# A change to a kernel

A Trainium2 kernel in raw Bass. Each change is traced through the code before it is run; then its result is given, and at the end why.

## The inputs

From the reference program:

~~~python
kernel_name = 'mk_lm_tower_d1_tok_ids768_r4_78b94b'
~~~

The reference program's inputs, by name, type and shape:

~~~text
x: int32 [16, 128]
mask_BS_i1_0: int32 [16, 128]
L0_tok_word_emb: float32 [50257, 192]
L0_tok_pos_emb: float32 [512, 192]
L0_tok_type_emb: float32 [2, 192]
L0_tok_ln_gamma: float32 [192]
L0_tok_ln_beta: float32 [192]
L0_attn_w_qkv: float32 [576, 192]
L0_attn_w_proj: float32 [192, 192]
L0_attn_b_proj: float32 [192]
L0_ffn_Wsc: float32 [192, 4]
L0_ffn_bsc: float32 [4]
L0_ffn_W1c: float32 [4, 192, 768]
L0_ffn_b1c: float32 [4, 768]
L0_ffn_W2c: float32 [4, 768, 192]
L0_ffn_b2c: float32 [4, 192]
L0_ffn_Wsu: float32 [192, 4]
L0_ffn_bsu: float32 [4]
L0_ffn_W1u: float32 [4, 192, 768]
L0_ffn_b1u: float32 [4, 768]
L0_ffn_W2u: float32 [4, 768, 192]
L0_ffn_b2u: float32 [4, 192]
~~~

## The kernel

This version passes the check below. Parts that the changes do not touch are left out, as marked.

~~~python
from contextlib import ExitStack
import concourse.bass as bass
from concourse import mybir
F32 = mybir.dt.float32
F16 = mybir.dt.float16
BF16 = mybir.dt.bfloat16
I32 = mybir.dt.int32
ALU = mybir.AluOpType
ACT = mybir.ActivationFunctionType
AX = mybir.AxisListType.X
ds = bass.ds
P = 128
SEQS = 16
NT = SEQS
N = NT * P
D = 192
D2 = D - P
DX = 2 * P
# ... lines 19 to 21 left out
CH = HEADS // RG
QC = CH * P
F = 768
FC = F // P
E = 4
CAP = N // E
LAG = 6
TC = NT + E - 1
TU = (N - CAP) // P + E - 1
TT = TC + TU
EPS = 1e-5
XS = 2.0 ** 11
VS = 2.0 ** -3
UN = 1.0 / (XS * XS)
# ... lines 36 to 39 left out
LEVELS = 7
STEPS = 15
# ... lines 42 to 44 left out
def upto(engine, semaphore, count):
    if not isinstance(count, int) or count > 0:
        engine.wait_ge(semaphore, count)
def clip(count, most):
    return min(count, most) if isinstance(count, int) else count
# ... lines 50 to 56 stand in the diff
        def sem(name):
            return ctx.enter_context(nc.semaphore(name))
        ident = sb("ident", [P, P], F32)
        before = sb("before", [P, P], F16)
# ... lines 61 to 65 left out
        iota_s = sb("iota_s", [P, P], F32)
# ... lines 67 to 72 stand in the diff
        pos_sb = sb("pos_sb", [P, D], F32)
        ty = sb("ty", [P, 2, D], F32)
        gamma_sb = sb("gamma_sb", [P, D], F32)
# ... lines 76 to 82 stand in the diff
        w_hi = sb("w_hi", [P, AC], F16)
# ... lines 84 to 119 left out
        xn2 = sb("xn2", [P, 2, DX], F32)
        x2t = sb("x2t", [P, 2, P], F32)
        logits = sb("logits", [P, NT, 2 * E], F32)
        R2 = NT * 2
        top = sb("top", [P, R2], F32)
        lg = sb("lg", [P, R2, E], F32)
# ... lines 126 to 139 stand in the diff
        above = sb("above", [P, 2, NT, E * STEPS], F16)
# ... lines 141 to 144 left out
        n_over = sb("n_over", [P, E], F32)
# ... lines 146 to 167 stand in the diff
        oh_s = st[:, 0:N // 2].bitcast(F16).rearrange("p (t s) -> p t s", t=NT)
        at0 = N // 2 + 3 * F
        oh_t = st[:, at0:at0 + NT * TC].rearrange("p (i t) -> p i t", i=NT)
        oh_m = st[:, at0 + NT * TC:at0 + 2 * NT * TC].bitcast(F16).rearrange("p (i a t) -> p i a t", i=NT, a=2)
        inv = sb("inv", [P, 2, TC], F32)
        empty = sb("empty", [P, TC], F32)
        out_f = sb("out_f", [P, TC], F32)
        experts = sb("experts", [1, TT], I32)
        idx_in = sb("idx_in", [P, TT], I32)
# ... lines 177 to 179 left out
        bank = ctx.enter_context(nc.psum_tensor("bank", [P, 8, 512], F32))
        V_BANK, X2_BANK, T_BANK, Q_BANK = 4, 5, 6, 7
        s_ids, s_emb, s_small, s_wqkv, s_biases, s_b2 = sem("s_ids"), sem("s_emb"), sem("s_small"), sem("s_wqkv"), sem("s_biases"), sem("s_b2")
# ... lines 183 to 188 left out
        s_const, s_pconst, s_types, s_pt = sem("s_const"), sem("s_pconst"), sem("s_types"), sem("s_pt")
        s_bproj, s_add, s_e, s_zero = sem("s_bproj"), sem("s_add"), sem("s_e"), sem("s_zero")
# ... lines 191 to 194 left out
        s_mv = [sem(f"s_mv{n}") for n in range(3)]
# ... lines 196 to 202 stand in the diff
        s_max = [sem(f"s_max{r}") for r in range(RG)]
# ... lines 204 to 207 left out
        s_O, s_rd, s_att = sem("s_O"), sem("s_rd"), sem("s_att")
        s_xn2 = sem("s_xn2")
# ... lines 210 to 215 stand in the diff
        s_rkx, s_rank = sem("s_rkx"), sem("s_rank")
        s_w1 = sem("s_w1")
        s_XT, s_xhi, s_xlo = sem("s_XT"), sem("s_xhi"), sem("s_xlo")
# ... lines 219 to 225 stand in the diff
                body(i)
        at_step = {i: n for n, i in enumerate((-2, -1, 1, 3, 5, 7, 9, 11))}
        at_tile = {i: 2 * E + n for n, i in enumerate((8, 11, 12, 13, 14, 15, 16, 17))}
        def lookup(engine, found, first, n):
            got = nc.values_load_multi_w_load_instructions(
                experts[0:1, ds(first, n)], engines=[engine], min_val=0, max_val=2 * E - 1,
                skip_runtime_bounds_check_because="a count of E - 1 comparisons, plus 0 or E")[1]
            for m in range(n):
                found[first + m] = got[m]
        block = ctx.enter_context(nc.Block())
        @block.sync
        def _(sp):
            sp.dma_start(ids_sb[:, :], ids).then_inc(s_ids, 16)
            sp.dma_start(pos_sb[:, :], pos).then_inc(s_emb, 16)
            sp.dma_start(wide(ty[:, :, :]), type_emb.broadcast_to([P, 2 * D])).then_inc(s_emb, 16)
            sp.dma_start(types_sb[:, :], types).then_inc(s_emb, 16)
            sp.dma_start(bproj_sb[:, :], b_proj.broadcast_to([P, D])).then_inc(s_bproj, 16)
            sp.dma_start(gamma_sb[:, :], gamma.broadcast_to([P, D])).then_inc(s_small, 16)
            sp.dma_start(beta_sb[:, :], beta.broadcast_to([P, D])).then_inc(s_small, 16)
# ... lines 245 to 251 stand in the diff
                sp.dma_start(w1_f[:, x % 2, :], wexp[:, x * WE:x * WE + 2 * F]).then_inc(s_exp[x % 2], 16)
            def load_second(x):
                sp.dma_start(e_2[:, x, :], wexp[:, x * WE + 2 * F:(x + 1) * WE]).then_inc(s_exp2, 16)
            load_first(0)
            load_first(1)
            def body(i):
# ... lines 258 to 262 left out
                if within(n, NT):
                    sp.wait_ge(s_h2, n + 1)
                    upto(sp, s_out0, 16 * n)
                    sp.dma_start(out[ds(n * P, P), :], h2[:, n % 2, :]).then_inc(s_out0, 16)
# ... lines 267 to 277 left out
        def _(pool):
# ... lines 279 to 283 left out
            pool.affine_select(out=ident[:, :], in_=ident[:, :], compare_op=ALU.not_equal, fill=1.0,
                               base=0, pattern=[[-1, P]], channel_multiplier=1).then_inc(s_const, 1)
            pool.affine_select(out=before[:, :], in_=ones[:, :], compare_op=ALU.is_gt, fill=0.0,
                               base=0, pattern=[[1, P]], channel_multiplier=-1).then_inc(s_const, 1)
# ... lines 288 to 306 left out
            def first_norm(n):
                pool.wait_ge(s_rs, n + 2)
                upto(pool, s_T, n - 1)
                at = (n + 1) % 2
                for lo, to in ((0, 0), (P, D)):
                    pool.tensor_scalar(xn[:, n % 2, to:to + D - lo], h[:, n, lo:], mv[:, at, 1, 0:1], rstd[:, at, 1:2],
                                       ALU.subtract, ALU.mult).then_inc(s_xn, 1)
            def second_norm(n):
# ... lines 315 to 317 left out
                at = (n + LAG) % 2
                pool.tensor_scalar(xn2[:, n % 2, 0:D], h2[:, n % 2, :], mv[:, at, 2, 0:1], rstd[:, at, 2:3],
                                   ALU.subtract, ALU.mult).then_inc(s_xn2, 1)
            pool.wait_ge(s_ids, 16)
# ... lines 322 to 327 stand in the diff
                if within(i + 4, NT + LAG):
# ... lines 329 to 334 left out
                    second_norm(i - 2)
# ... lines 336 to 349 stand in the diff
                if g in (0, TC):
                    pool.wait_ge(s_route, 1 + (g == TC))
                upto(pool, s_XT, g - GB + 1)
                pool.indirect_dma_start(
                    out=xg[:, g % GB, :], out_offset=None, in_=xrows,
                    in_offset=bass.IndirectOffsetOnAxis(ap=idx_in[:, g:g + 1], axis=0)).then_inc(s_gather[g % GB], 16)
            def scatter(o):
                if o in (0, TC):
                    pool.wait_ge(s_route_out, 1 + (o == TC))
                if o == TC:
                    for n in range(YB):
                        pool.wait_ge(s_scatter[n], 16 * len(range(n, TC, YB)))
# ... lines 362 to 376 left out
        def _(act_e):
# ... lines 378 to 384 left out
            def piece_hi(n):
# ... lines 386 to 389 left out
                else:
                    upto(act_e, s_esplit, n - 1)
                    act_e.activation(masked[:, :], w1_f[:, x % 2, F:2 * F], ACT.Copy,
                                     scale=low_rows[:, :]).then_inc(s_ehi, 1)
            def queries(n):
                if within(n, NT):
                    act_e.wait_ge(s_Q, n + 1)
                    act_e.activation(q_sb[:, n % 2, :], bank[:, Q_BANK, 0:QC], ACT.Copy,
                                     scale=low_heads[:, :]).then_inc(s_q, 1)
# ... lines 399 to 406 left out
            def turned(n, r):
                if within(n, NT):
                    act_e.wait_ge(s_PT[r], n + 1)
                    upto(act_e, s_O, n)
                    act_e.activation(probs_t[:, r, :, :].rearrange("p c k -> p (c k)"),
                                     bank[:, r, 0:QC], ACT.Copy).then_inc(s_PTe[r], 1)
            def rows_hi(n):
                if within(n, NT + 3):
                    act_e.wait_ge(s_T, n + 1)
                    upto(act_e, s_VY, n)
                    lo, hi = (0 if within(n, NT) else DX), (2 * DX if within(n - 3, NT) else DX)
                    act_e.activation(t_hi[:, lo:hi], bank[:, T_BANK, lo:hi], ACT.Copy, scale=XS).then_inc(s_Thi, 1)
# ... lines 419 to 425 stand in the diff
                if within(n, NT):
                    act_e.wait_ge(s_O, n + 1)
                    upto(act_e, s_OB, n)
                    act_e.activation(o_t[:, :], bank[:, Q_BANK, 0:QC], ACT.Copy).then_inc(s_OT, 1)
# ... lines 430 to 432 left out
            def body(i):
# ... lines 434 to 443 left out
                halves_hi(i)
# ... lines 445 to 451 stand in the diff
            def expert_hi(t):
                act_e.wait_ge(s_XT, t + 1)
                upto(act_e, s_H[1], t - 1)
                act_e.activation(xg_hi[:, t % 2, :], bank[:, 4, 0:DX], ACT.Copy,
                                 scale=XS).then_inc(s_xhi, 1)
            found = {}
            act_e.wait_ge(s_route, 1)
            lookup(mybir.EngineType.Activation, found, 0, TC)
# ... lines 460 to 468 stand in the diff
                    piece_hi(at_tile[t])
                upto(act_e, s_Y, t - 1)
                for half in range(2):
                    act_e.wait_ge(s_H[half], t + 1)
                    for f in range(half * 3, half * 3 + 3):
                        ins = act_e.activation(
# ... lines 475 to 477 left out
                            scale=UN)
                    ins.then_inc(s_g[half], 1)
        @block.vector
        def _(dve):
            stt = dve.scalar_tensor_tensor
            dve.wait_ge(s_const, 5)
            dve.tensor_scalar(low_heads_i[:, :], low_heads_i[:, :], HD, None, ALU.bitwise_and).then_inc(s_r, 1)
            dve.wait_ge(s_r, 1)
            dve.memset(v_sb[:, :, :, HD:], 1.0).then_inc(s_v, 1)
            dve.wait_ge(s_v, 1)
# ... lines 488 to 494 stand in the diff
            dve.tensor_copy(types_f[:, :], types_sb[:, :]).then_inc(s_types, 1)
            dve.wait_ge(s_pt, 2)
            dve.wait_ge(s_types, 1)
            dve.wait_ge(s_zero, 3)
            def projection_bias():
                dve.wait_ge(s_bproj, 16)
                dve.memset(row_xs[:, :], XS).then_inc(s_bias, 1)
                dve.tensor_scalar(bias_f[:, 0, :], bproj_sb[:, :], VS / UN / XS, None, ALU.mult).then_inc(s_bias, 1)
# ... lines 503 to 505 left out
                dve.tensor_tensor(bias_f[:, 1, :], bias_f[:, 0, :], bias_h[:, 0, :], ALU.subtract).then_inc(s_bias, 1)
                dve.tensor_scalar(bias_m[:, 0, :], bias_h[:, 0, :], ident[:, 0:1], None, ALU.mult).then_inc(s_bias, 1)
# ... lines 508 to 581 left out
            def normalised(n):
                if within(n, NT):
                    dve.wait_ge(s_OB, n + 1)
                    o = bank[:, X2_BANK, 0:QC].rearrange("p (h e) -> p h e", h=HEADS)
                    dve.reciprocal(rden[:, :, :], o[:, :, HD:HD + 1]).then_inc(s_rd, 1)
                    dve.wait_ge(s_rd, n + 1)
                    upto(dve, s_T, n + 3)
                    for h0, at in ((0, 0), (P // HD, D)):
                        g = HEADS - h0
                        dve.tensor_tensor(att[:, at:at + g * HD].rearrange("p (h e) -> p h e", h=g),
                                          o[:, h0:HEADS, 0:HD], rden[:, h0:HEADS, :].broadcast_to([P, g, HD]),
                                          ALU.mult).then_inc(s_att, 1)
            def residual(n):
                if within(n, NT):
                    dve.wait_ge(s_VY, n + 4)
                    upto(dve, s_out0, 16 * (n - 1))
                    upto(dve, s_xn2, n - 1)
                    stt(out=h2[:, n % 2, :], in0=bank[:, V_BANK, D:2 * D], scalar=UN / VS,
# ... lines 600 to 606 stand in the diff
                if i in at_step:
                    piece_lo(at_step[i])
            def maxima(n, r):
                if within(n, NT):
                    dve.wait_ge(s_S[r], n + 1)
                    upto(dve, s_P[r], n)
                    dve.tensor_reduce(negmax[:, r, :], bank[:, r, 0:QC].rearrange("p (c k) -> p c k", c=CH),
                                      AX, ALU.max, negate=True).then_inc(s_max[r], 1)
# ... lines 615 to 618 left out
            def stats_of_h2(n):
                bn_stats(2, h2[:, n % 2, :], s_h2, n)
            def body(i):
                bn_aggr(2, i - 3, (i - 3 + LAG) % 2, s_xn2, i - 3 - 1)
                maxima(i, 3)
                logits_out(i - 5)
                maxima(i, 2)
                values_out(i)
                keys_out(i + 1)
                normalised(i - 1)
# ... lines 629 to 648 left out
            def own(*written):
                for ins in written:
# ... lines 651 to 690 stand in the diff
                    dve.tensor_tensor(late[:, 1, :, :], under[:, :, :], oh_r[:, :, 0, :], ALU.mult))
                own(dve.tensor_tensor(late[:, 2, :, :], late[:, 0, :, :], late[:, 1, :, :], ALU.add))
# ... lines 693 to 750 stand in the diff
                if level > 0:
                    dve.wait_ge(s_cnt, level)
                    own(stt(out=passed[:, old, :, 0:STEPS],
# ... lines 754 to 756 left out
                if level < LEVELS:
# ... lines 758 to 760 left out
                    dve.tensor_tensor(above[:, now, :, :].rearrange("p i (e m) -> p i e m", e=E),
                                      keys[:, :, :].unsqueeze(3).broadcast_to([P, NT, E, STEPS]),
                                      cand[:, now, :, :].unsqueeze(1).broadcast_to([P, NT, E, STEPS]),
                                      ALU.is_ge).then_inc(s_above, 1)
# ... lines 765 to 775 left out
            def rows_lo(t):
                dve.wait_ge(s_xhi, t + 1)
                stt(out=xg_lo[:, t % 2, :], in0=bank[:, 4, 0:DX], scalar=XS,
                    in1=xg_hi[:, t % 2, :], op0=ALU.mult, op1=ALU.subtract).then_inc(s_xlo, 1)
            def rows_out(o):
# ... lines 781 to 784 left out
                dve.tensor_tensor(yb[:, :], bank[:, 5, 0:D], wide(b2_sb[:, ds(found[o], 1), :]), ALU.add).then_inc(s_yb, 1)
# ... lines 786 to 788 left out
                dve.tensor_scalar(y[:, o % YB, :], yb[:, :], slot_scale[:, o:o + 1], None, ALU.mult).then_inc(s_y, 1)
            dve.wait_ge(s_b2, 16)
            found = {}
            dve.wait_ge(s_route, 1)
            lookup(mybir.EngineType.DVE, found, 0, TC)
            copy_w1(0)
# ... lines 795 to 803 stand in the diff
                    rows_lo(t + 1)
# ... lines 805 to 807 left out
                if t <= LEVELS:
                    thresholds(t)
# ... lines 810 to 821 stand in the diff
            pe.wait_ge(s_const, 5)
            def transposed(b, at, rows):
                pe.transpose(bank[:, b, at:at + P], rows[:, 0:P], ident[:, :])
# ... lines 825 to 871 left out
            def attended_t(n, first):
                if within(n, NT):
# ... lines 874 to 876 left out
                    pe.wait_ge(s_att, 2 * (n + 1))
                    ins = transposed(T_BANK, DX, att[:, :])
                    if not first or n + 3 >= NT:
                        ins.then_inc(s_T, 1)
            def second_t(n):
                if within(n, NT):
                    pe.wait_ge(s_xn2, n + 1)
                    upto(pe, s_x2t, n)
                    pe.wait_ge(s_att, 2 * clip(n + 3, NT))
                    ins = transposed(X2_BANK, 0, xn2[:, n % 2, :])
                    ins.then_inc(s_X2, 1)
            def weighted(n):
                if within(n, NT):
# ... lines 890 to 892 left out
                    pe.wait_ge(s_q, clip(n + 2, NT))
# ... lines 894 to 906 left out
            def queries_of(n):
                if within(n, NT):
                    upto(pe, s_OT, n - 1)
                    heads_of(0, Q_BANK, s_Q)
            def turned_back(n):
                if within(n, NT):
                    pe.wait_ge(s_OT, n + 1)
                    upto(pe, s_x2t, n - 2)
                    for c in range(CH):
                        ins = pe.transpose(bank[:, X2_BANK, c * P:(c + 1) * P], o_t[:, c * P:(c + 1) * P], ident[:, :])
                    ins.then_inc(s_OB, 1)
            def values_of(m):
# ... lines 919 to 925 stand in the diff
                                   ((x0h, hi), (x0h, lo), (x0l, hi), (x1h, mix), (x1l, mix)))
                    if within(m - 3, NT):
# ... lines 928 to 930 left out
                        hi, lo, mix = parts(2 * QC + D, D)
                        to = bank[:, V_BANK, D:2 * D]
                        pe.matmul(to, row_xs[:, :], bias_rows[:, :], start=True, stop=False)
# ... lines 934 to 947 stand in the diff
                values_of(i)
                embedded_t(i + 1, True)
                attended_t(i - 2, False)
                scores(i)
                second_t(i - 4)
                weighted(i - 1)
                keys_of(i + 1)
# ... lines 955 to 959 left out
            def counts(of, done):
                at = bank[:, 7, 0:(NT + 1) * E]
# ... lines 962 to 966 left out
                ins = pe.matmul(at, ones[:, :], of[:, NT:, :].broadcast_to([P, NT + 1, E]), start=False, stop=True)
                ins.then_inc(done, 1)
# ... lines 969 to 974 stand in the diff
                ins.then_inc(s_inv, 1)
            pe.wait_ge(s_ohx, 1)
            counts(ohx, s_pre)
# ... lines 978 to 980 left out
            pe.wait_ge(s_route, 1)
# ... lines 982 to 986 left out
            found = {}
            lookup(mybir.EngineType.PE, found, 0, TC)
# ... lines 989 to 997 stand in the diff
                    pe.wait_ge(s_above, t)
                    for n in range(NT):
                        ins = pe.matmul(bank[:, 6, 0:E * STEPS], ones[:, :], above[:, (t - 1) % 2, n, :],
                                        start=(n == 0), stop=(n == NT - 1))
                    ins.then_inc(s_cnt, 1)
                if t == LEVELS + 1:
                    pe.wait_ge(s_rkx, 1)
                    counts(rkx, s_rank)
# ... lines 1006 to 1012 stand in the diff
                    x0l, x1l = xg_lo[:, par, 0:P], xg_lo[:, par, P:DX]
# ... lines 1014 to 1022 left out
                if 0 <= t - 1:
# ... lines 1024 to 1026 left out
                    to = bank[:, 5, 0:D]
                    for c in range(FC):
                        ins = pe.matmul(to, act[:, 1 - par, c * P:(c + 1) * P],
# ... lines 1030 to 1037 stand in the diff
    from concourse import mybir as mb
    from concourse.bass_utils import run_bass_kernel_spmd as run
    a = {k: np.asarray(v) for k, v in inputs.items()}
    laid = {}
# ... lines 1042 to 1049 left out
    def halves(w):
        return np.stack([w[:P], np.concatenate([w[P:], w[P:]])])
    w = a["L0_attn_w_qkv"].T
    twice = [np.repeat(w[:, n * D:(n + 1) * D].reshape(D, HEADS, 1, HD), 2, axis=2).reshape(D, QC)
# ... lines 1054 to 1061 stand in the diff
        np.concatenate([*halves(w1[e]), w2[e].reshape(FC, P, D).transpose(1, 0, 2).reshape(P, FC * D)], axis=1)
        for e in range(2 * E)], axis=1)
    laid["b1"] = np.concatenate([a["L0_ffn_b1c"], a["L0_ffn_b1u"]]).reshape(2 * E, FC, P).transpose(2, 0, 1)
# ... lines 1065 to 1071 left out
    args.append(nc.dram_tensor("xrows", (N, DX), mb.dt.float32).ap())
# ... lines 1073 to 1076 left out
~~~

## The check

Each version is built for the chip and then run in the instruction-level simulator with its race detector on. The run must end, and the outputs must be finite and agree with the reference within bounds. A version can fail by a data race, a semaphore race, a deadlock, NaN or inf, wrong values, a read of memory that it has not written, or a refusal by the build. The simulator fills memory that was never written with NaN and refuses most reads of bytes that still belong to an earlier tile.

## Change 1, to the kernel above

~~~diff
--- before.py
+++ after.py
@@ -50,7 +50,7 @@
 def within(i, n):
     return not isinstance(i, int) or 0 <= i < n
 def build(nc, ids, types, word, pos, type_emb, gamma, beta, wqkvp, b_proj,
-          wr, br, wexp, b1, b2, xrows, out):
+          wr, wexp, b1, b2, xrows, out):
     with ExitStack() as ctx:
         def sb(name, shape, dt):
             return ctx.enter_context(nc.sbuf_tensor(name, shape, dt))
@@ -67,6 +67,8 @@
         iota_t = sb("iota_t", [P, TC], F32)
         token1 = sb("token1", [P, NT], F32)
         iota_m = sb("iota_m", [P, STEPS], F32)
+        ranked = sb("ranked", [P, E], F32)
+        iota_r = sb("iota_r", [P, NT], F32)
         ids_sb = sb("ids_sb", [P, NT], I32)
         types_sb = sb("types_sb", [P, NT], I32)
         types_f = sb("types_f", [P, NT], F32)
@@ -76,7 +78,6 @@
         beta_sb = sb("beta_sb", [P, D], F32)
         bproj_sb = sb("bproj_sb", [P, D], F32)
         wr_sb = sb("wr_sb", [P, 2, 2 * E], F32)
-        br_sb = sb("br_sb", [P, 2 * E], F32)
         b1_sb = sb("b1_sb", [P, 2 * E, FC], F32)
         b2_sb = sb("b2_sb", [P, 2 * E, D], F32)
         AC = 2 * QC + D + D
@@ -126,14 +127,14 @@
         ex = sb("ex", [P, R2, E], F32)
         den = sb("den", [P, R2], F32)
         rec = sb("rec", [P, R2], F32)
-        pr = sb("pr", [P, R2, E], F32)
+        ex_max = sb("ex_max", [P, R2], F32)
         pmax = sb("pmax", [P, R2], F32)
-        eq = sb("eq", [P, R2, E], F32)
-        seen = sb("seen", [P, 2, R2], F32)
         oh = sb("oh", [P, R2, E], F16)
         pm_rec = sb("pm_rec", [P, R2], F32)
         scale = sb("scale", [P, R2], F32)
-        pm_c = sb("pm_c", [P, NT], F32)
+        chosen = sb("chosen", [P, R2, E], F32)
+        first = sb("first", [P, R2], F32)
+        held = sb("held", [P, E, NT], F32)
         keys = sb("keys", [P, NT, E], F32)
         cand = sb("cand", [P, 2, E, STEPS], F32)
         passed = sb("passed", [P, 2, E, STEPS + 1], F32)
@@ -146,22 +147,18 @@
         late = sb("late", [P, 3, NT, E], F32)
         dropped = sb("dropped", [P, NT], F32)
         ohx = sb("ohx", [P, NT + 1, E], F16)
-        tot = sb("tot", [P, E], F32)
-        tiles_i = sb("tiles_i", [P, E], I32)
         ends = sb("ends", [P, 3, 2 * E], F32)
         ge = sb("ge", [P, TC, E - 1], F32)
         tile_e = sb("tile_e", [P, TC], F32)
         pos2 = sb("pos2", [P, NT, E], F32)
         pos3 = sb("pos3", [P, NT, E], F32)
-        slot = sb("slot", [P, NT], F32)
-        slot_i = sb("slot_i", [P, NT], I32)
+        slot_i = sb("slot_i", [P, 2, NT], I32)
         slot_hi = sb("slot_hi", [P, NT], I32)
         slot_lo = sb("slot_lo", [P, NT], I32)
-        slot_hf = sb("slot_hf", [P, NT], F32)
-        slot_lf = sb("slot_lf", [P, NT], F32)
         valid = sb("valid", [P, NT], F32)
         tokv = sb("tokv", [P, NT], F32)
         scv = sb("scv", [P, NT], F32)
+        scale_c = scale[:, :].rearrange("p (i r) -> p i r", r=2)[:, :, 0]
         st = stage
         bias_f = st[:, 2 * AC:2 * AC + 2 * D].rearrange("p (a d) -> p a d", a=2)
         bias_m = st[:, 2 * AC + 2 * D:2 * AC + 4 * D].rearrange("p (a d) -> p a d", a=2)
@@ -196,7 +193,7 @@
         s_ve, s_rs = sem("s_ve"), sem("s_rs")
         s_hg, s_h, s_bias, s_xn = sem("s_hg"), sem("s_h"), sem("s_bias"), sem("s_xn")
         s_T, s_Thi, s_Tlo = sem("s_T"), sem("s_Thi"), sem("s_Tlo")
-        s_Q, s_K, s_VY = sem("s_Q"), sem("s_K"), sem("s_VY")
+        s_Q, s_K, s_VY, s_R = sem("s_Q"), sem("s_K"), sem("s_VY"), sem("s_R")
         s_q, s_k = sem("s_q"), sem("s_k")
         s_v, s_h2 = sem("s_v"), sem("s_h2")
         s_S = [sem(f"s_S{r}") for r in range(RG)]
@@ -210,6 +207,8 @@
         s_X2, s_x2t, s_lg = sem("s_X2"), sem("s_x2t"), sem("s_lg")
         s_r = sem("s_r")
         s_ex = sem("s_ex")
+        s_top = sem("s_top")
+        s_shifted, s_pperm_in, s_pperm = sem("s_shifted"), sem("s_pperm_in"), sem("s_pperm")
         s_ohx, s_pre, s_perm, s_inv = sem("s_ohx"), sem("s_pre"), sem("s_perm"), sem("s_inv")
         s_route, s_route_out = sem("s_route"), sem("s_route_out")
         s_above, s_cnt = sem("s_above"), sem("s_cnt")
@@ -219,7 +218,7 @@
         s_H = [sem("s_H0"), sem("s_H1")]
         s_g = [sem("s_g0"), sem("s_g1")]
         s_Y, s_yb, s_y = sem("s_Y"), sem("s_yb"), sem("s_y")
-        N_CONST = 9
+        N_CONST = 11
         wide = lambda t: t.rearrange("p t d -> p (t d)")
         def each_step(body):
             for i in range(-9, NT + 9):
@@ -245,7 +244,6 @@
             sp.dma_start(st[:, 0:AC], wqkvp[0]).then_inc(s_wqkv, 16)
             sp.dma_start(st[:, AC:2 * AC], wqkvp[1]).then_inc(s_wqkv, 16)
             sp.dma_start(wr_sb[:, :, :], wr).then_inc(s_biases, 16)
-            sp.dma_start(br_sb[:, :], br.broadcast_to([P, 2 * E])).then_inc(s_biases, 16)
             sp.dma_start(b1_sb[:, :, :], b1).then_inc(s_biases, 16)
             def load_first(x):
                 upto(sp, s_esplit, 2 * (x - 1))
@@ -322,6 +320,11 @@
             word_rows(0)
             word_rows(1)
             word_rows(2)
+            for table, pattern, base, each in ((iota_s, [[1, P]], 0, 0), (iota_t, [[1, TC]], 0, 0),
+                                               (token1, [[P, NT]], 1, 1), (iota_m, [[1, STEPS]], 1, 0),
+                                               (ranked, [[-1, E]], E, 0), (iota_r, [[P, NT]], 0, 0)):
+                pool.iota(table[:, :], pattern=pattern, base=base, channel_multiplier=each,
+                          allow_small_or_imprecise_dtypes=True).then_inc(s_const, 1)
             pool.wait_ge(s_pt, 2)
             pool.wait_ge(s_zero, 3)
             def body(i):
@@ -336,14 +339,9 @@
                 if within(i + 6, NT):
                     embedding(i + 6)
             each_step(body)
-            pool.iota(iota_s[:, :], pattern=[[1, P]], base=0, channel_multiplier=0,
-                      allow_small_or_imprecise_dtypes=True).then_inc(s_const, 1)
-            pool.iota(iota_t[:, :], pattern=[[1, TC]], base=0, channel_multiplier=0,
-                      allow_small_or_imprecise_dtypes=True).then_inc(s_const, 1)
-            pool.iota(token1[:, :], pattern=[[P, NT]], base=1, channel_multiplier=1,
-                      allow_small_or_imprecise_dtypes=True).then_inc(s_const, 1)
-            pool.iota(iota_m[:, :], pattern=[[1, STEPS]], base=1, channel_multiplier=0,
-                      allow_small_or_imprecise_dtypes=True).then_inc(s_const, 1)
+            pool.wait_ge(s_pperm_in, 1)
+            pool.tensor_tensor(oh_m[:, :, 1, 0:TC], oh_t[:, :, 0:TC],
+                               scale_c.unsqueeze(2).broadcast_to([P, NT, TC]), ALU.mult).then_inc(s_pperm, 1)
             pool.wait_ge(s_x, 32 * NT)
             pool.wait_ge(s_out0, 16 * NT)
             def gather(g):
@@ -419,7 +417,7 @@
             def second_rows(n):
                 if within(n, NT):
                     act_e.wait_ge(s_X2, n + 1)
-                    upto(act_e, s_VY, n + 5)
+                    upto(act_e, s_R, n)
                     act_e.activation(x2t[:, :, :].rearrange("p a t -> p (a t)"), bank[:, X2_BANK, 0:DX],
                                      ACT.Copy).then_inc(s_x2t, 1)
             def attended(n):
@@ -445,7 +443,7 @@
                 rows_hi(i + 1)
                 second_rows(i - 4)
             each_step(body)
-            act_e.wait_ge(s_r, 3)
+            act_e.wait_ge(s_shifted, 1)
             act_e.activation(ex[:, :, :], lg[:, :, :], ACT.Exp).then_inc(s_ex, 1)
             act_e.activation(warm[:, :], ident[0:1, 0:1], ACT.Gelu).then_inc(s_warm, 1)
             act_e.wait_ge(s_warm, 2)
@@ -460,9 +458,9 @@
             expert_hi(0)
             for t in range(TT):
                 par = t % 2
-                if t == TC - 1:
+                if TC - 5 <= t < TC:
                     act_e.wait_ge(s_route, 2)
-                    lookup(mybir.EngineType.Activation, found, TC, TU)
+                    lookup(mybir.EngineType.Activation, found, TC + 3 * (t - TC + 5), 3)
                 if t + 1 < TT:
                     expert_hi(t + 1)
                 if t in at_tile:
@@ -488,7 +486,7 @@
             dve.tensor_scalar(low_heads[:, :], low_heads_i[:, :], UN * SCORE / HD, None, ALU.mult).then_inc(s_dconst, 1)
             dve.memset(mv[:, :, :, :].rearrange("p a m c -> p (a m c)"), 1.0).then_inc(s_zero, 1)
             for n in range(2):
-                dve.memset(xn2[:, n, D:DX], 0.0).then_inc(s_zero, 1)
+                dve.memset(xn2[:, n, D:DX], 1.0).then_inc(s_zero, 1)
             dve.wait_ge(s_emb, 16 * 3)
             dve.tensor_tensor(pos_sb[:, :], pos_sb[:, :], ty[:, 0, :], ALU.add).then_inc(s_pt, 1)
             dve.tensor_tensor(ty[:, 1, :], ty[:, 1, :], ty[:, 0, :], ALU.subtract).then_inc(s_pt, 1)
@@ -600,7 +598,7 @@
                         in1=h[:, n, :], op0=ALU.mult, op1=ALU.add).then_inc(s_h2, 1)
             def logits_out(n):
                 if within(n, NT):
-                    dve.wait_ge(s_VY, n + 6)
+                    dve.wait_ge(s_R, n + 1)
                     dve.tensor_copy(wide(logits[:, ds(n, 1), :]),
                                     bank[:, V_BANK, QC:QC + 2 * E]).then_inc(s_lg, 1)
             def halves_lo(i):
@@ -651,40 +649,38 @@
                     ins.then_inc(s_r, 1)
                 count[0] += len(written)
                 dve.wait_ge(s_r, count[0])
-            dve.wait_ge(s_lg, NT)
-            dve.wait_ge(s_biases, 16 * 3)
             by_router = logits[:, :, :].rearrange("p i (r e) -> p (i r) e", r=2)
             spread = lambda t, n: t.unsqueeze(2).broadcast_to([P, n, E])
-            own(dve.tensor_tensor(logits[:, :, :], logits[:, :, :],
-                                  br_sb[:, :].unsqueeze(1).broadcast_to([P, NT, 2 * E]), ALU.add))
-            dve.tensor_reduce(top[:, :], by_router, AX, ALU.max).then_inc(s_rd, 1)
-            dve.wait_ge(s_rd, NT + 1)
-            own(dve.tensor_tensor(lg[:, :, :], by_router, spread(top[:, :], R2), ALU.subtract))
-            dve.wait_ge(s_ex, 1)
-            own(dve.tensor_reduce(den[:, :], ex[:, :, :], AX, ALU.add))
-            own(dve.reciprocal(rec[:, :], den[:, :]))
-            own(dve.tensor_tensor(pr[:, :, :], ex[:, :, :], spread(rec[:, :], R2), ALU.mult))
-            own(dve.tensor_reduce(pmax[:, :], pr[:, :, :], AX, ALU.max))
+            in_order = lambda t, n: t.unsqueeze(1).broadcast_to([P, n, E])
             common = pmax[:, :].rearrange("p (i r) -> p i r", r=2)[:, :, 0]
-            own(dve.tensor_tensor(eq[:, :, :], pr[:, :, :], spread(pmax[:, :], R2), ALU.is_equal))
-            own(dve.tensor_copy(oh[:, :, 0], eq[:, :, 0]),
-                dve.tensor_tensor(oh[:, :, 1], eq[:, :, 1], eq[:, :, 0], ALU.is_gt),
-                dve.tensor_tensor(seen[:, 0, :], eq[:, :, 1], eq[:, :, 0], ALU.max),
-                dve.reciprocal(pm_rec[:, :], pmax[:, :]))
-            own(dve.tensor_tensor(oh[:, :, 2], eq[:, :, 2], seen[:, 0, :], ALU.is_gt),
-                dve.tensor_tensor(seen[:, 1, :], eq[:, :, 2], seen[:, 0, :], ALU.max),
-                dve.tensor_tensor(scale[:, :], pmax[:, :], pm_rec[:, :], ALU.mult))
-            own(dve.tensor_tensor(oh[:, :, 3], eq[:, :, 3], seen[:, 1, :], ALU.is_gt),
-                dve.memset(ohx[:, NT, :], 0.0),
+            oh_r = oh[:, :, :].rearrange("p (i r) e -> p i r e", r=2)
+            scale_r = scale[:, :].rearrange("p (i r) -> p i r", r=2)
+            chosen_c = chosen[:, :, :].rearrange("p (i r) e -> p i r e", r=2)[:, :, 0, :]
+            first_c = first[:, :].rearrange("p (i r) -> p i r", r=2)[:, :, 0]
+            own(dve.memset(ohx[:, NT, :], 0.0),
                 dve.memset(passed[:, 0, :, STEPS], 0.0),
                 dve.memset(ends[:, :, 0:E], 0.0))
             dve.wait_ge(s_const, N_CONST)
-            oh_r = oh[:, :, :].rearrange("p (i r) e -> p i r e", r=2)
-            scale_r = scale[:, :].rearrange("p (i r) -> p i r", r=2)
-            def route_in(u):
-                if u == 0:
-                    dve.tensor_copy(ohx[:, 0:NT, :], oh_r[:, :, 0, :]).then_inc(s_ohx, 1)
-                    return
+            dve.wait_ge(s_lg, NT)
+            own(dve.tensor_reduce(top[:, :], by_router, AX, ALU.max))
+            dve.tensor_tensor(lg[:, :, :], by_router, spread(top[:, :], R2), ALU.subtract).then_inc(s_shifted, 1)
+            dve.wait_ge(s_shifted, 1)
+            own(stt(out=chosen[:, :, :], in0=lg[:, :, :], scalar=0.0, in1=in_order(ranked[:, :], R2),
+                    op0=ALU.is_ge, op1=ALU.mult))
+            own(dve.tensor_reduce(first[:, :], chosen[:, :, :], AX, ALU.max))
+            dve.tensor_tensor(ohx[:, 0:NT, :], chosen_c, spread(first_c, NT), ALU.is_equal).then_inc(s_ohx, 1)
+            own(dve.tensor_tensor(oh[:, :, :], chosen[:, :, :], spread(first[:, :], R2), ALU.is_equal))
+            dve.wait_ge(s_ex, 1)
+            own(dve.tensor_reduce(den[:, :], ex[:, :, :], AX, ALU.add),
+                dve.tensor_reduce(ex_max[:, :], ex[:, :, :], AX, ALU.max))
+            def probabilities_1():
+                own(dve.reciprocal(rec[:, :], den[:, :]))
+            def probabilities_2():
+                own(dve.tensor_tensor(pmax[:, :], ex_max[:, :], rec[:, :], ALU.mult))
+                own(dve.reciprocal(pm_rec[:, :], pmax[:, :]))
+            def probabilities_3():
+                own(dve.tensor_tensor(scale[:, :], pmax[:, :], pm_rec[:, :], ALU.mult))
+            def route_in():
                 dve.wait_ge(s_rank, 1)
                 own(stt(out=late[:, 0, :, :], in0=bank[:, 7, 0:NT * E].rearrange("p (i e) -> p i e", e=E),
                         scalar=float(CAP), in1=rkx[:, 0:NT, :], op0=ALU.is_ge, op1=ALU.mult),
@@ -693,58 +689,72 @@
                 own(dve.tensor_reduce(dropped[:, :], late[:, 2, :, :], AX, ALU.add))
                 dve.tensor_tensor(ohx[:, 0:NT, :], oh_r[:, :, 1, :], spread(dropped[:, :], NT),
                                   ALU.mult).then_inc(s_ohx, 1)
-            def route_tiles(u):
-                n_t, t0 = (TC, 0) if u == 0 else (TU, TC)
-                dve.wait_ge(s_ohx, u + 1)
+            def route_kept():
+                dve.wait_ge(s_ohx, 2)
                 own(dve.tensor_reduce(valid[:, :], ohx[:, 0:NT, :], AX, ALU.add))
                 own(dve.tensor_tensor(tokv[:, :], token1[:, :], valid[:, :], ALU.mult),
-                    dve.tensor_tensor(scv[:, :], scale_r[:, :, u], valid[:, :], ALU.mult))
+                    dve.tensor_tensor(scv[:, :], scale_r[:, :, 1], valid[:, :], ALU.mult))
+            pre = bank[:, 7, 0:NT * E].rearrange("p (i e) -> p i e", e=E)
+            def route_ranks(u):
                 dve.wait_ge(s_pre, u + 1)
-                own(dve.tensor_scalar(tot[:, :], bank[:, 7, NT * E:(NT + 1) * E], float(P - 1), None, ALU.add))
-                own(dve.tensor_copy(tiles_i[:, :], tot[:, :]))
-                own(dve.tensor_scalar(tiles_i[:, :], tiles_i[:, :], 7, None, ALU.logical_shift_right))
-                own(dve.tensor_copy(ends[:, 0, E:], tiles_i[:, :]))
-                own(dve.tensor_tensor(ends[:, 1, E:], ends[:, 0, E:], ends[:, 0, E - 1:2 * E - 1], ALU.add))
+                own(dve.tensor_tensor(pos3[:, :, :], pre, ohx[:, 0:NT, :], ALU.mult),
+                    dve.tensor_tensor(held[:, :, :], bank[:, 7, NT * E:(NT + 1) * E].unsqueeze(2).broadcast_to([P, E, NT]),
+                                      iota_r[:, :].unsqueeze(1).broadcast_to([P, E, NT]), ALU.is_gt))
+                with nc.allow_low_precision(reason="sums of one whole number and zeros"):
+                    own(dve.tensor_reduce(ends[:, 0, E:], held[:, :, :], AX, ALU.add),
+                        dve.tensor_reduce(slot_i[:, 0, :], pos3[:, :, :], AX, ALU.add))
+                own(dve.tensor_tensor(ends[:, 1, E:], ends[:, 0, E:], ends[:, 0, E - 1:2 * E - 1], ALU.add),
+                    dve.tensor_scalar(slot_lo[:, :], slot_i[:, 0, :], P - 1, None, ALU.bitwise_and))
+            def route_tiles(u):
                 own(dve.tensor_tensor(ends[:, 2, E:], ends[:, 1, E:], ends[:, 1, E - 2:2 * E - 2], ALU.add))
-                pre = bank[:, 7, 0:NT * E].rearrange("p (i e) -> p i e", e=E)
+                own(stt(out=pos2[:, :, :], in0=in_order(ends[:, 2, E - 1:2 * E - 1], NT),
+                        scalar=float(P), in1=pre, op0=ALU.mult, op1=ALU.add))
+                own(dve.tensor_tensor(pos3[:, :, :], pos2[:, :, :], ohx[:, 0:NT, :], ALU.mult))
+                with nc.allow_low_precision(reason="sums of one whole number and zeros"):
+                    own(dve.tensor_reduce(slot_i[:, 1, :], pos3[:, :, :], AX, ALU.add))
+                own(dve.tensor_scalar(slot_hi[:, :], slot_i[:, 1, :], 7, None, ALU.logical_shift_right))
+            def route_experts(u):
+                n_t, t0 = (TC, 0) if u == 0 else (TU, TC)
                 own(dve.tensor_tensor(ge[:, 0:n_t, :], iota_t[:, 0:n_t].unsqueeze(2).broadcast_to([P, n_t, E - 1]),
-                                      ends[:, 2, E:2 * E - 1].unsqueeze(1).broadcast_to([P, n_t, E - 1]), ALU.is_ge),
-                    stt(out=pos2[:, :, :], in0=ends[:, 2, E - 1:2 * E - 1].unsqueeze(1).broadcast_to([P, NT, E]),
-                        scalar=float(P), in1=pre, op0=ALU.mult, op1=ALU.add))
-                own(dve.tensor_reduce(tile_e[:, 0:n_t], ge[:, 0:n_t, :], AX, ALU.add),
-                    dve.tensor_tensor(pos3[:, :, :], pos2[:, :, :], ohx[:, 0:NT, :], ALU.mult))
-                own(dve.tensor_scalar(experts[0:1, t0:t0 + n_t], tile_e[0:1, 0:n_t], float(E * u), None, ALU.add),
-                    dve.tensor_reduce(slot[:, :], pos3[:, :, :], AX, ALU.add))
-            def route_one_hots(u):
+                                      ends[:, 2, E:2 * E - 1].unsqueeze(1).broadcast_to([P, n_t, E - 1]), ALU.is_ge))
+                own(dve.tensor_reduce(tile_e[:, 0:n_t], ge[:, 0:n_t, :], AX, ALU.add))
+                own(dve.tensor_scalar(experts[0:1, t0:t0 + n_t], tile_e[0:1, 0:n_t], float(E * u), None, ALU.add))
+            def one_hot_hi(u):
                 n_t = TC if u == 0 else TU
-                own(dve.tensor_copy(slot_i[:, :], slot[:, :]))
-                own(dve.tensor_scalar(slot_hi[:, :], slot_i[:, :], 7, None, ALU.logical_shift_right),
-                    dve.tensor_scalar(slot_lo[:, :], slot_i[:, :], P - 1, None, ALU.bitwise_and))
-                own(dve.tensor_copy(slot_hf[:, :], slot_hi[:, :]),
-                    dve.tensor_copy(slot_lf[:, :], slot_lo[:, :]))
-                own(dve.tensor_tensor(oh_t[:, :, 0:n_t], slot_hf[:, :].unsqueeze(2).broadcast_to([P, NT, n_t]),
-                                      iota_t[:, 0:n_t].unsqueeze(1).broadcast_to([P, NT, n_t]), ALU.is_equal),
-                    dve.tensor_tensor(oh_s[:, :, :], slot_lf[:, :].unsqueeze(2).broadcast_to([P, NT, P]),
-                                      iota_s[:, :].unsqueeze(1).broadcast_to([P, NT, P]), ALU.is_equal))
-                for a, value in enumerate((tokv, scv)):
-                    ins = dve.tensor_tensor(oh_m[:, :, a, 0:n_t], oh_t[:, :, 0:n_t],
-                                            value[:, :].unsqueeze(2).broadcast_to([P, NT, n_t]), ALU.mult)
-                ins.then_inc(s_perm, 1)
+                ins = dve.tensor_tensor(oh_t[:, :, 0:n_t], slot_hi[:, :].unsqueeze(2).broadcast_to([P, NT, n_t]),
+                                        iota_t[:, 0:n_t].unsqueeze(1).broadcast_to([P, NT, n_t]), ALU.is_equal)
+                if u == 0:
+                    ins.then_inc(s_pperm_in, 1)
+                    dve.wait_ge(s_pperm_in, 1)
+                else:
+                    own(ins)
+            def one_hot_lo():
+                return dve.tensor_tensor(oh_s[:, :, :], slot_lo[:, :].unsqueeze(2).broadcast_to([P, NT, P]),
+                                         iota_s[:, :].unsqueeze(1).broadcast_to([P, NT, P]), ALU.is_equal)
+            def one_hot_of(a, value, n_t):
+                return dve.tensor_tensor(oh_m[:, :, a, 0:n_t], oh_t[:, :, 0:n_t],
+                                         value.unsqueeze(2).broadcast_to([P, NT, n_t]), ALU.mult)
             def route_out(u):
                 n_t, t0 = (TC, 0) if u == 0 else (TU, TC)
                 dve.wait_ge(s_inv, u + 1)
+                dve.tensor_scalar(idx_in[:, t0:t0 + n_t], bank[:, 7, 256:256 + n_t], -1.0, 0.0, ALU.add,
+                                  ALU.max).then_inc(s_route, 1)
                 own(dve.tensor_copy(inv[:, :, 0:n_t],
                                     bank[:, 7, 256:256 + 2 * n_t].rearrange("p (a t) -> p a t", a=2)))
-                dve.tensor_scalar(idx_in[:, t0:t0 + n_t], inv[:, 0, 0:n_t], -1.0, 0.0, ALU.add,
-                                  ALU.max).then_inc(s_route, 1)
                 own(dve.tensor_scalar(empty[:, 0:n_t], inv[:, 0, 0:n_t], 0.0, float(2 * N), ALU.is_equal, ALU.mult),
                     dve.tensor_copy(slot_scale[:, t0:t0 + n_t], inv[:, 1, 0:n_t]))
                 own(stt(out=out_f[:, 0:n_t], in0=inv[:, 0, 0:n_t], scalar=-1.0, in1=empty[:, 0:n_t],
                         op0=ALU.add, op1=ALU.add))
                 dve.tensor_copy(idx_out[:, t0:t0 + n_t], out_f[:, 0:n_t]).then_inc(s_route_out, 1)
-            route_in(0)
+            probabilities_1()
+            probabilities_2()
+            route_ranks(0)
             route_tiles(0)
-            route_one_hots(0)
+            probabilities_3()
+            one_hot_hi(0)
+            one_hot_of(0, token1[:, :], TC)
+            one_hot_lo().then_inc(s_perm, 1)
+            route_experts(0)
             route_out(0)
             def thresholds(level):
                 now, old = level % 2, (level - 1) % 2
@@ -795,9 +805,9 @@
             own(dve.tensor_tensor(keys[:, :, :], oh_r[:, :, 0, :], spread(common, NT), ALU.mult))
             rows_lo(0)
             for t in range(TT + 2):
-                if t == TC - 1:
+                if TC - 5 <= t < TC:
                     dve.wait_ge(s_route, 2)
-                    lookup(mybir.EngineType.DVE, found, TC, TU)
+                    lookup(mybir.EngineType.DVE, found, TC + 3 * (t - TC + 5), 3)
                 if 0 <= t - 2:
                     rows_out(t - 2)
                 if t + 1 < TT:
@@ -810,12 +820,18 @@
                 if t == LEVELS:
                     ranks_in()
                 if t == LEVELS + 1:
-                    route_in(1)
+                    route_in()
                 if t == LEVELS + 2:
+                    route_kept()
+                    route_ranks(1)
                     route_tiles(1)
+                    route_experts(1)
                 if t == LEVELS + 3:
-                    route_one_hots(1)
-                if t == LEVELS + 4:
+                    one_hot_hi(1)
+                    one_hot_of(0, tokv[:, :], TU)
+                    one_hot_of(1, scv[:, :], TU)
+                    one_hot_lo().then_inc(s_perm, 1)
+                if t == LEVELS + 5:
                     route_out(1)
         @block.tensor
         def _(pe):
@@ -919,7 +935,6 @@
                 if within(m, NT + 5):
                     upto(pe, s_v, clip(m, NT) + 1)
                     upto(pe, s_h2, clip(m - 3, NT))
-                    upto(pe, s_lg, m - 5)
                     if within(m, NT):
                         hi, lo, mix = parts(2 * QC, D)
                         ins = five(bank[:, V_BANK, 0:D],
@@ -934,14 +949,16 @@
                         for lhs, rhs in ((a0h, hi), (a0h, lo), (a0l, hi), (a1h, mix)):
                             pe.matmul(to, lhs, rhs, start=False, stop=False)
                         ins = pe.matmul(to, a1l, mix, start=False, stop=True)
+                    if within(m, NT + 3):
+                        ins.then_inc(s_VY, 1)
                     if within(m - 5, NT):
                         if m == 5:
-                            pe.wait_ge(s_biases, 16 * 3)
+                            pe.wait_ge(s_biases, 16 * 2)
                         pe.wait_ge(s_x2t, m - 4)
+                        upto(pe, s_lg, m - 5)
                         at = bank[:, V_BANK, QC:QC + 2 * E]
                         pe.matmul(at, x2t[:, 0, :], wr_sb[:, 0, :], start=True, stop=False)
-                        ins = pe.matmul(at, x2t[:, 1, :], wr_sb[:, 1, :], start=False, stop=True)
-                    ins.then_inc(s_VY, 1)
+                        pe.matmul(at, x2t[:, 1, :], wr_sb[:, 1, :], start=False, stop=True).then_inc(s_R, 1)
             def body(i):
                 turn(i - 1, 3)
                 turn(i - 1, 2)
@@ -969,6 +986,8 @@
             def invert(u):
                 n_t = TC if u == 0 else TU
                 pe.wait_ge(s_perm, u + 1)
+                if u == 0:
+                    pe.wait_ge(s_pperm, 1)
                 at = bank[:, 7, 256:256 + 2 * n_t].rearrange("p (a t) -> p a t", a=2)
                 for n in range(NT):
                     ins = pe.matmul(at, oh_s[:, n, :], oh_m[:, n, :, 0:n_t], start=(n == 0), stop=(n == NT - 1))
@@ -989,9 +1008,9 @@
             rows_t(0)
             for t in range(TT + 1):
                 par = t % 2
-                if t == TC - 1:
+                if TC - 5 <= t < TC:
                     pe.wait_ge(s_route, 2)
-                    lookup(mybir.EngineType.PE, found, TC, TU)
+                    lookup(mybir.EngineType.PE, found, TC + 3 * (t - TC + 5), 3)
                 if t + 1 < TT:
                     rows_t(t + 1)
                 if 1 <= t <= LEVELS:
@@ -1006,7 +1025,7 @@
                 if t == LEVELS + 2:
                     pe.wait_ge(s_ohx, 2)
                     counts(ohx, s_pre)
-                if t == LEVELS + 4:
+                if t == LEVELS + 5:
                     invert(1)
                 if t < TT:
                     x0h, x1h = xg_hi[:, par, 0:P], xg_hi[:, par, P:DX]
@@ -1030,8 +1049,7 @@
                                         wide(e_2[:, ds(found[o], 1), c * D:(c + 1) * D]),
                                         start=(c == 0), stop=(c == FC - 1))
                     ins.then_inc(s_Y, 1)
-_ORDER = ["ids", "types", "word", "pos", "type_emb", "gamma", "beta", "wqkvp", "b_proj", "wr", "br",
-          "wexp", "b1", "b2"]
+_ORDER = ["ids", "types", "word", "pos", "type_emb", "gamma", "beta", "wqkvp", "b_proj", "wr", "wexp", "b1", "b2"]
 def kernel(**inputs):
     import numpy as np
     import concourse.bacc as bacc
@@ -1054,8 +1072,8 @@
              for n in range(2)]
     laid["wqkvp"] = halves(np.concatenate(twice + [w[:, 2 * D:], a["L0_attn_w_proj"].T], axis=1))
     wr = np.concatenate([a["L0_ffn_Wsc"], a["L0_ffn_Wsu"]], axis=1)
-    laid["wr"] = np.stack([wr[:P], np.concatenate([wr[P:], np.zeros_like(wr[P:])])]).transpose(1, 0, 2)
-    laid["br"] = np.concatenate([a["L0_ffn_bsc"], a["L0_ffn_bsu"]])[None]
+    br = np.concatenate([a["L0_ffn_bsc"], a["L0_ffn_bsu"]])[None]
+    laid["wr"] = np.stack([wr[:P], np.concatenate([wr[P:], br, np.zeros_like(wr[P + 1:])])]).transpose(1, 0, 2)
     w1 = np.concatenate([a["L0_ffn_W1c"], a["L0_ffn_W1u"]])
     w2 = np.concatenate([a["L0_ffn_W2c"], a["L0_ffn_W2u"]])
     laid["wexp"] = np.concatenate([
~~~

### Trace

1. Hunks in order.
   - `br`, `br_sb` and their DMA go, so `s_biases` carries two DMAs.
   - `ranked`, `iota_r`, `ex_max`, `chosen`, `first`, `held` arrive. `pr`, `eq`, `seen`, `pm_c`, `tot`, `tiles_i`, `slot`, `slot_hf`, `slot_lf` leave. `slot_i` becomes [P,2,NT], and `scale_c` is a view.
   - New semaphores: `s_R`, `s_top`, `s_shifted`, `s_pperm_in`, `s_pperm`. `N_CONST` goes from 9 to 11.
   - Pool: four iotas move ahead of the steps, two more join them, and Pool builds `oh_m[:, :, 1, 0:TC]`.
   - ACT: `second_rows` waits on `s_R`, Exp waits on `s_shifted`, and the lookup runs in threes.
   - DVE: the `xn2` pad becomes 1.0, `logits_out` waits on `s_R`, and routing is rewritten.
   - PE: `s_VY` is raised before the router matmuls, `s_R` after them, and the `s_lg` wait moves down. `invert(0)` waits on `s_pperm`, and `invert(1)` runs at LEVELS + 5.
   - Host: `br` becomes a row of `wr`.

2. Bias through the pad. The second half of `wr` is 64 weight rows, 1 bias row and 63 zero rows, 128 in all. `xn2` columns 192 to 255 are 1.0, so row 64 of `x2t[:, 1, :]` is 1 and meets the bias row. The other pad rows meet zeros. Could the ones reach `xrows`? The store lines are left out. `pool.wait_ge(s_x, 32 * NT)` counts two DMAs a tile, and the expert weights repeat their last 64 rows, but the printed lines do not settle it. No fault is shown.

3. Constants. Five `s_const` increments plus six give 11. The waits for 5 concern the earlier group, and DVE waits for 11 before it reads `ranked`, `token1` or `iota_r`. The iota tables have their own buffers, and no earlier reader is printed.

4. Choice of expert. `ranked` is 4,3,2,1. `chosen` is (lg >= 0) times rank, and its maximum is the lowest index among ties. `first` is at least 1, so `is_equal` gives exactly one hot. Each stage is closed by `own` or `dve.wait_ge(s_shifted, 1)`. ACT reads `lg` only after that same increment.

5. Tile counts. `held` is count > 0,128,...,1920. Counts 0, 1, 128, 129 and 2048 give 0, 1, 1, 2 and 16, which is the ceiling. The expert start is a multiple of 128, so `slot_lo` taken from the rank alone equals the old low bits. `slot_hi` comes from `pos2`. Each DVE operation has at most one PSUM input. Integer outputs stand inside `allow_low_precision`.

6. Pool's share of `oh_m`. `scale` is written and owned in `probabilities_3` before `one_hot_hi(0)` raises `s_pperm_in`. Pool writes a = 1 while DVE writes a = 0, which are separate f16 runs of TC elements. Both only read `oh_t`. Does DVE overwrite `oh_t` for u = 1 under Pool's read? PE waits for `s_pperm` before `invert(0)`, and DVE waits for `s_inv` in `route_out(0)`. That chain closes it. All operands are SBUF, so Pool may take them.

7. Bank 7 in `route_out`. `s_route` now rises before the `inv` copy reads bank 7. The next printed PE write there is `counts(rkx, s_rank)`, which waits for `s_rkx` from DVE, and `ranks_in` stands later in the DVE stream. DVE's FIFO places the copy first.

8. Split lookup. TC = 19 and TU = 12 + 3 = 15. Trips t = 14..18 read 19..21, 22..24, ..., 31..33, which is 15 entries. `route_out(1)` is at t = LEVELS + 5 = 12, before DVE's own wait at 14. PE's `invert(1)` is also at t = 12, after DVE's t = 10 work. No cycle appears, and `found[19]` exists before trip 19.

9. Counts of `s_VY`. The increments come for m = 0..18, 19 in total. `residual(15)` waits for 19, and `rows_hi(18)` waits for 18. `s_R` increments for m = 5..20, 16 in total, and `logits_out(15)` waits for 16. At m = 19 and 20 `ins` is not used. The printed waits are satisfiable.

10. The moved `s_lg` wait. Can the value matmuls of m write bank 4 while DVE reads the logits of m-6? For m below NT, `upto(pe, s_v, clip(m, NT) + 1)` needs `values_out(m-1)`, and in DVE body m-1 `logits_out(m-6)` stands before it in a strict FIFO. That side is ordered for those m.

11. The other side of the split. Before, for m = 5, PE issued value matmuls, projection matmuls and router matmuls, all into `V_BANK`, and only the last raised `s_VY`. DVE therefore read bank 4 with PE finished there. Now `ins.then_inc(s_VY, 1)` fires on the last projection matmul, with `s_VY` = 6. PE then waits for `s_x2t` >= 1, and `upto(pe, s_lg, 0)` is empty. It next writes `bank[:, V_BANK, QC:QC + 2 * E]`.

12. What does DVE do at `s_VY` = 6? `residual(2)` waits for 6 and reads `bank[:, V_BANK, D:2 * D]`. `values_out(5)` takes the values from the same bank (its body is left out). Is any wait between them and the router matmuls? `s_x2t` comes from ACT, whose `second_rows(0)` needs `s_X2` and not this residual. The next `s_v` and `s_h2` waits that could cover these reads stand at the head of `values_of(6)`, too late. Nothing orders the pair.

13. Middle trip, m = 10: the router waits are `s_x2t` >= 6 and `s_lg` >= 5. The latter is `logits_out(4)` in DVE body 9, ahead of `values_out(10)` and of `residual(7)`, which needs `s_VY` = 11. Both waits can be met while those reads run. The last trip with a DVE residual is m = 18: `residual(15)` needs 19, while the router needs `s_lg` >= 13. It is open too.

14. Do disjoint columns save it? The columns read stop at 2D and the router writes from QC. The Trainium skill's PSUM page says a TensorE write beside a VectorE read in one bank and quadrant collides even at disjoint columns, and that guarding must be by bank and quadrant. Both accesses use all 128 partitions, so all four quadrants are shared. The router matmuls follow the signalling matmul closely, which makes overlap likely.

15. Weighing. Routing arithmetic, one-hot sharing, lookups and printed counts hold. The one fault is the unordered pair on bank 4, first open at m = 5 and repeated up to m = 18. It changes no bytes that both sides use, yet by bank and quadrant it is still a bank conflict. The forecast is a data race of the PSUM bank kind. The doubt is whether timing, or how the check judges disjoint columns, lets it through.

Verdict before the run: it fails with a data race (chance of passing: 40 in 100).

### Result

The version failed with a data race.

~~~text
PsumBankConflict: PSUM bank conflict (core 0): DVE READ(bank) and the earlier PE WRITE(bank) both use PSUM bank 4, partitions 0-31, and nothing orders them: the earlier instruction is PE instruction #430 and engine DVE is only synchronized with PE instructions through #428.
Prior Instruction I-5787 :  PE Matmult out=[dt.float32@bank_set+2432:[[4096, 128], [1, 8]]] in=[dt.float32@wr_sb_set+8:[[16, 128], [1, 8]], dt.float32@x2t_set+128:[[256, 128], [1, 128]]] start_tensor_calc=False stop_tensor_calc=True tile_size=(128, 128) tile_position=(0, 0)  update:S[s_R]++1
Current Instruction I-3608 : DVE TensorScalarPtr wait:S[s_xn2]>=1 out=[dt.float32@h2_set:[[384, 128], [1, 192]]] in=[dt.float32@bank_set+2240:[[4096, 128], [1, 192]], 0.0000019073486328125, dt.float32@h_set+384:[[3072, 128], [1, 192]]] op0=AluOpType.mult reverse0=False op1=AluOpType.add reverse1=False apply_transpose=False is_tensor_scalar_addr=False is_scalar_tensor_tensor=True is_tensor_tensor_scan=False negate_second_output=False  update:S[s_h2]++1
~~~

## Trying a fix

Steps 11 and 12: PE #430 is the router matmul raising `s_R`; the DVE read is `residual(2)`, on bank 4. The router needs `s_h2` at `m - 2`. For m = 17 and 18 the lowered `s_lg` wait also leaves projection unguarded by printed waits.

~~~diff
--- before.py
+++ after.py
@@ -936,4 +936,5 @@
                     upto(pe, s_v, clip(m, NT) + 1)
                     upto(pe, s_h2, clip(m - 3, NT))
+                    upto(pe, s_lg, m - 5)
                     if within(m, NT):
                         hi, lo, mix = parts(2 * QC, D)
@@ -956,5 +957,5 @@
                             pe.wait_ge(s_biases, 16 * 2)
                         pe.wait_ge(s_x2t, m - 4)
-                        upto(pe, s_lg, m - 5)
+                        upto(pe, s_h2, clip(m - 2, NT))
                         at = bank[:, V_BANK, QC:QC + 2 * E]
                         pe.matmul(at, x2t[:, 0, :], wr_sb[:, 0, :], start=True, stop=False)
~~~

At m = 5 the router now waits for `s_h2` = 3, which is `residual(2)`; from m = 18 the count stays at 16. The early `s_VY` remains. `values_out(m)` follows `logits_out(m - 5)`, which waits for the router. The message shows DVE reaching the residual without the router, so a cycle is unlikely. Left-out lines and the untested routing could still hide a second fault. Chance of passing: 76 in 100.

The patched version passed the check.

The run confirms that the two edits together order the router matmuls after `residual(m - 3)` without a deadlock; the patched version was not run on a chip. The patch cures the fault and keeps the early `s_VY`. It gives up the router's overlap with that residual, and the lowered place of the `s_lg` wait. That second edit was not tested alone, and left-out waits may already order m = 17 and 18.

## Why change 1 failed

The deciding rule is the Trainium skill's PSUM page: different engines must be kept apart by bank and quadrant, even at disjoint columns. In the passing kernel `s_VY` rose only after the router matmuls, which protected the residual's read. That page reports error 1004 and mostly wrong data for the reader when the two overlap in time, so the kernel could also give wrong data on a chip. That is not run.

The trace in hindsight. The trace's forecast was right, and steps 11 and 12 decided it for `residual(2)`. Steps 12 and 13 are wrong about `values_out`. In the printed DVE body `logits_out(i - 5)` stands before `values_out(i)` and waits for `s_R`, which the router of that same m raises. So `values_out(5)` and `values_out(10)` come after their routers, and the residuals are the open reads.

Step 5 says too much: the integer sums into `slot_i` stand inside `allow_low_precision`, but the integer outputs `slot_lo`, `slot_hi`, `experts` and `idx_in` do not.

Step 10 checked the moved `s_lg` wait for m below NT and stopped there. At m = 16 `values_out(15)` still covers it; at m = 17 and 18 no printed wait does.

The overlap called "likely" in step 14 was a guess about timing; the reported fault is missing order. Step 2 left the ones in the pad open because the `xrows` store is not printed. The patched version leaves that pad and the new routing alone, and it passes, which settles those doubts for this check.

To carry over. When a completion increment is moved ahead of later matmuls in the same PSUM bank, list every read or write by another engine that the old increment released and check that something orders each against those matmuls, by bank and quadrant rather than by column.
